# A change to a kernel

A Trainium2 kernel in raw Bass. Each change is traced through the code before it is run; then its result is given, and at the end why.

## The inputs

From the reference program:

~~~python
kernel_name = 'mk_adaln_attn_ffn_d1_seqx_r4_2db937'
~~~

The reference program's inputs, by name, type and shape:

~~~text
x: float32 [32, 64, 1024]
cond_128: float32 [32, 128]
fside_S_0: float32 [64]
L0_cond_W0: float32 [128, 128]
L0_cond_b0: float32 [128]
L0_cond_W1: float32 [128, 128]
L0_cond_b1: float32 [128]
L0_cond_W2: float32 [128, 8]
L0_cond_b2: float32 [8]
L0_cond_weight: float32 [8, 64, 64, 1]
L0_cond_bias_k: float32 [8, 64]
L0_attn_w_attn: float32 [3072, 1024]
L0_attn_w_proj: float32 [1024, 1024]
L0_attn_adapter_wte: float32 [10, 1024]
L0_attn_gating: float32 [1]
L0_cond2_weight: float32 [64, 16, 9]
L0_cond2_c_weight: float32 [64, 128]
L0_ffn_W_base: float32 [1024, 1024]
L0_ffn_b_base: float32 [1024]
L0_ffn_W_router: float32 [8, 1024]
L0_ffn_A: float32 [8, 16, 1024]
L0_ffn_B: float32 [8, 1024, 16]
~~~

## The kernel

This version passes the check below. Parts that the changes do not touch are left out, as marked.

~~~python
from contextlib import ExitStack
import numpy as np
import concourse.bass as bass
from concourse import mybir
F32 = mybir.dt.float32
F32R = mybir.dt.float32r
U32 = mybir.dt.uint32
ALU = mybir.AluOpType
ACT = mybir.ActivationFunctionType
AX = mybir.AxisListType.X
ds = bass.ds
P = 128
NB, NC, L = 32, 64, 1024
TOK = NB * NC
HD = 32
GH = P // HD
NG = L // P
UT = 512
NU = TOK // UT
UB = UT // NC
UP = UB // 2
# ... lines 22 to 27 stand in the diff
TAPS, CG = 9, 16
KW = NC + NA
SW = P
PH = 8
CONV = NC // CG
NF = L + NE * RANK + NE
HALF, KH = L // 2, KC // 2
NJ = NP // 2
NPROD = 7
# ... lines 37 to 39 left out
NPREP, PREP = 16, HALF // 2
HIDDEN = NE * RANK + NE
SCALE = 1.0 / float(np.sqrt(HD))
ASCALE = 1.0 / float(np.sqrt(L))
LORA_SCALE = 32 / RANK
HALF_SWAP = [(i + HD // 2) % HD for i in range(HD)]
Q_, K_, V_ = 0, 1, 2
# ... lines 47 to 54 left out
class Space:
    def __init__(self, nc, prefix, at):
        self.nc, self.prefix, self.at = nc, prefix, at
    def take(self, name, shape, dt=F32):
        t = self.nc.alloc_sbuf_tensor_at(f"{self.prefix}_{name}", shape, dt, offset=self.at)
        self.at += -(-int(np.prod(shape[1:])) * 4 // 32) * 32
        return t
def split_columns(t, widths):
    ends = np.cumsum(widths)
    return [t[:, int(e - w):int(e)] for w, e in zip(widths, ends)]
def mixing(nc, ctx, d, psum, z, z_f, z_raw, ctx_dram, aggb_dram, first_weights, places):
    wst, whi, wlo, whi_f, w_first, w_hi, w_lo = first_weights
# ... lines 67 to 69 left out
    def sem(name):
        return ctx.enter_context(nc.semaphore(name))
    sb = Space(nc, "m", tiny_at).take
# ... lines 73 to 78 left out
    ident = sb("ident", [NB, NB])
# ... lines 80 to 84 left out
    sb = Space(nc, "m", small_at).take
# ... lines 86 to 92 left out
    aggT = Space(nc, "m", aggT_at).take("aggT", [P, NP, 2, NC])
    NX = len(x_at)
    xbuf = [Space(nc, "m", at).take(f"x{j}", [P, L]) for j, at in enumerate(x_at)]
    aggb = [Space(nc, "m", at).take(f"aggb{u}", [P, UT]) for u, at in enumerate(aggb_at)]
    mlp_in = sem("m_mlp_in")
    consts = sem("m_consts")
# ... lines 99 to 102 left out
    cleared = sem("m_cleared")
# ... lines 104 to 123 left out
    NCONST = 5
# ... lines 125 to 127 left out
    def z_place(z, i, part):
        return z[:, i // UP, part, :, i % UP * P:(i % UP + 1) * P]
# ... lines 130 to 134 left out
    class Sync:
# ... lines 136 to 139 left out
        def load_w(sp, x):
            sp.dma_start(wst[:, :, x, :], d["wqkvT"][0][:, :, x, :]).then_inc(w_first[x], 16)
        def begin(sp):
            sp.dma_start(mlp[:], d["mlp"]).then_inc(mlp_in, 16)
            sp.dma_start(mix[:], d["mix"]).then_inc(consts, 16)
            sp.dma_start(fside[:], d["fside"]).then_inc(consts, 16)
            sp.dma_start(b2[:], d["b2"]).then_inc(consts, 16)
            sp.dma_start(ident[:], d["ident"][0:NB, 0:NB]).then_inc(consts, 16)
            sp.dma_start(biask[:], d["biask"]).then_inc(consts, 16)
            Sync.load_x(sp, 0)
            Sync.load_w(sp, K_)
# ... lines 151 to 160 left out
            Sync.load_w(sp, Q_)
    class Tensor:
        def begin(pe):
# ... lines 164 to 169 left out
            pe.wait_ge(consts, 16 * NCONST)
# ... lines 171 to 174 left out
            pe.matmul(turned_bank[:, 0:NB], att_wide[:].rearrange("b o k -> b (o k)"), ident[:], start=True, stop=True
# ... lines 176 to 179 left out
            for n in range(OB):
                for b in range(2):
                    mm = pe.matmul(agg_psum[n // 2][NC * b:NC * (b + 1), 256 * (n % 2):256 * (n % 2 + 1)],
                                   mixw[:, n * NC:(n + 1) * NC], att_sel[:, b, :, :].rearrange("p o i -> p (o i)"),
                                   start=True, stop=True)
                if n % 2:
                    mm.then_inc(agg_mm, 1)
# ... lines 187 to 190 left out
        def mix(pe, i):
# ... lines 192 to 195 left out
            for c in range(KC):
                mm = pe.matmul(slot_bank(i, c // 4)[:, (c % 4) * P:(c % 4 + 1) * P], xbuf[i % NX][:, c * P:(c + 1) * P],
                               aggT[:, i, :, :].rearrange("p b o -> p (b o)"), start=True, stop=True)
            mm.then_inc(z_mm, 1)
    class Scalar:
        def begin(act):
            for n, (h, b) in enumerate(((h0, b0), (h1, b1))):
# ... lines 203 to 207 left out
            act.activation(attT[:], turned_bank[0:NM, 0:NB], ACT.Copy).then_inc(attT_copied, 1)
            act.wait_ge(aggb_mm, 1)
            act.wait_ge(aggb_spread, 1)
            act.activation(aggb_rows[:], small_bank[0:NB, 256:256 + NC], ACT.Copy).then_inc(aggb_copied, 1)
            Scalar.weight_hi(act, K_)
            act.wait_ge(agg_mm, 1)
            act.wait_ge(cleared, 1)
            for i0, i1 in HALVES:
                for b in range(2):
                    agg_copy(lambda o, i: act.activation(o, i, ACT.Copy), 0, b, i0, i1).then_inc(agg_copied[0], 1)
                if i0 == 0:
                    act.wait_ge(aggb_wide, 1)
                    act.activation(aggb[0][:], turned_bank[:], ACT.Copy).then_inc(aggb_in[0], 16)
        def weight_hi(act, x):
            act.wait_ge(w_first[x], 16)
            act.activation(whi[:, :, x, :], wst[:, :, x, :], ACT.Copy).then_inc(w_hi[x], 1)
        def high(act, i):
            act.wait_ge(z_sum, i + 1)
            act.activation(z_place(z, i, 0), raw_place(i), ACT.Copy).then_inc(z_hi, 1)
    class Vector:
        def begin(dve):
            dve.memset(ones[:], 1.0).then_inc(ones_set, 1)
            dve.wait_ge(consts, 16 * NCONST)
# ... lines 231 to 235 left out
            dve.tensor_scalar(att[:], small_bank[0:NB, 128:128 + NM], stat[:, 0:1], None, ALU.subtract).then_inc(soft, 1)
# ... lines 237 to 251 left out
            dve.tensor_tensor(aggb_diag[:],
                              small_bank[0:UB, 256:256 + NC].rearrange("p (a o) -> p a o", a=1).broadcast_to([UB, UB, NC]),
                              ident[0:UB, 0:UB].rearrange("p (b a) -> p b a", a=1).broadcast_to([UB, UB, NC]), ALU.mult
                              ).then_inc(aggb_spread, 1)
            Vector.weight_lo(dve, K_)
            dve.wait_ge(agg_mm, 2)
            dve.wait_ge(cleared, 1)
# ... lines 259 to 261 left out
        def weight_lo(dve, x):
            dve.wait_ge(w_hi[x], 1)
            dve.tensor_tensor(wlo[:, :, x, :], wst[:, :, x, :], whi_f[:, :, x, :], ALU.subtract).then_inc(w_lo[x], 1)
        def add(dve, i):
# ... lines 266 to 268 left out
            if i % 2 == 0:
                dve.tensor_tensor(raw_place(i), psum[:, 0:1024].rearrange("p (c t) -> p c t", t=P),
                                  bias.broadcast_to([P, KC, P]), ALU.add).then_inc(z_sum, 1)
# ... lines 272 to 277 left out
        def low(dve, i):
            dve.wait_ge(z_hi, i + 1)
            dve.tensor_tensor(z_place(z, i, 1), raw_place(i), z_place(z_f, i, 0), ALU.subtract).then_inc(z_lo, 1)
    def clear(pool):
        pool.memset(aggT[:], 0.0).then_inc(cleared, 1)
    return (Sync, clear, Tensor, Scalar, Vector), ctx_out, z_mm, z_sum, z_lo
def program(nc, d, psum, z, zbase, y_dram, x1_dram, w_forms, ctx_dram, aggb_dram, weights, out):
    wst, whi, wlo, whi_f, w_first, w_in, w_hi, w_lo = weights
    bank = [psum[:, 512 * i:512 * (i + 1)] for i in range(8)]
    with ExitStack() as ctx:
        def sem(name):
            return ctx.enter_context(nc.semaphore(name))
        Z = 2 * KC * UT * 4
        FORM = 2 * KH * HALF * 4
        def at(name, place, shape, dt=F32):
            return Space(nc, "f", place).take(name, shape, dt)
        acts_at, staged_at = zbase + 2 * Z, zbase + NU * Z
        wide_at = staged_at + KC * 3 * P * 4
        spare_at = wide_at + FORM
        wform = [at(f"wform{i}", place, [P, 2, KH, HALF], F32R)
                 for i, place in enumerate([zbase + FORM * i for i in (0, 1, 2, 3, 6, 7)] + [wide_at])]
# ... lines 299 to 301 left out
        act_sum = [at(f"act_sum{f}", acts_at + 2 * PART * f + PART, [P, KH, P]) for f in range(8)]
        raw = at("raw", staged_at, [P, 2, KC, P])
        xt = [at("xt0", staged_at + 4 * PART, [P, L]), at("xt1", acts_at + 2 * PART * A21, [P, L])]
        s1 = at("s1", spare_at, [P, HALF])
        w12 = at("w12", spare_at + PART, [P, HALF])
        u2 = at("u2", spare_at + 2 * PART, [P, 2, HALF])
        assert spare_at + 4 * PART == staged_at + 3 * KC * 3 * P * 4
        prep_raw = at("prep_raw", staged_at, [P, NPROD, PREP])
        prep_lo = at("prep_lo", staged_at, [P, NPROD, PREP], F32R)
# ... lines 311 to 318 stand in the diff
        bbase = both.take("bbase", [P, L])
        toep = both.take("toep", [P, CONV, 2, P])
        iota = both.take("iota", [P, NE])
        x8 = both.take("x8", [P, 2 * CONV, L // PH + 1])
        attn = Space(nc, "a", both.at)
        sb = attn.take
        kbd = sb("kbd", [P, UB, KW])
        kbd_pad = sb("kbd_pad", [P, UB * (2 * 2 * NC - KW)])
# ... lines 327 to 333 stand in the diff
        gate = sb("gate", [P, 1])
        vT = sb("vT", [P, UT])
        vbd = sb("vbd", [P, UP, 2, 2, 2 * HD])
        prob = [sb(f"prob{t}", [P, 8, NC]) for t in range(2)]
        pT = [sb(f"pT{t}", [P, UP, P]) for t in range(2)]
        stat = sb("stat", [P, 2, 3, 8])
        aprob = sb("aprob", [P, UP, P], F32R)
# ... lines 341 to 352 stand in the diff
        pairs = Space(nc, "f", both.at)
        sb = pairs.take
        x1 = sb("x1", [P, 2, L])
        xn = sb("xn", [P, 2, L])
        loraB = sb("loraB", [P, 3, HALF])
        loraBlo = at("loraBlo", loraB.manual_sbuf_range[0], [P, 3, HALF], F32R)
        loraBhi = sb("loraBhi", [P, 3, HALF], F32R)
        wh = sb("wh", [P, KC, 2, HIDDEN])
        wh_both = at("wh_both", wh.manual_sbuf_range[0], [P, KC, 2, HIDDEN], F32R)
# ... lines 362 to 372 left out
        bS, bY, bQ, bK, bV = bank[0:4], bank[4], bank[5], bank[6], bank[7]
        bAT, bPT, bAD = bS[0], bS[1:3], bS[3]
        score_slots = psum[:, 0:GH * UP * SW].rearrange("p (h s c) -> p h s c", h=GH, c=SW)
        AKT, AVS = 2 * P, 3 * P
        AR = GH * NA
        bA, bC, bD, bB = bank[6], bank[5], bank[4], bank[7]
        prod_bank = (bA, bC, bD, bB, bA, bC, bB)
        bHT = psum[:, 2 * 512:4 * 512].rearrange("p (t n) -> p t n", t=2)
# ... lines 381 to 388 stand in the diff
        rot_step = sem("a_rot_step")
        vT_copied = sem("a_vT_copied")
        v_tr = sem("a_v_tr")
        vbd_set = sem("a_vbd_set")
        scores = sem("a_scores")
        masked = sem("a_masked")
        row_max = sem("a_row_max")
        shifted = sem("a_shifted")
# ... lines 397 to 411 left out
        akv_mm = sem("a_akv_mm")
        akv_copied = sem("a_akv_copied")
# ... lines 414 to 423 left out
        NCONST, NCLEAR, NFCONST = 10, 3, 3
# ... lines 425 to 431 left out
        prep_hi_out = sem("f_prep_hi_out")
# ... lines 433 to 472 left out
        parts, ctx_out, z_mm, z_sum, z_lo = mixing(
            nc, ctx, d, psum, z, z[:, :, :, :, :].bitcast(F32),
            [Space(nc, "f", zbase + u * Z + Z // 2).take(f"z_raw{u}", [P, KC, UT]) for u in range(NU)], ctx_dram, aggb_dram,
            (wst, whi, wlo, whi_f, w_first, w_hi, w_lo),
# ... lines 477 to 479 left out
        block = ctx.enter_context(nc.Block())
        def first(g, u):
            return isinstance(g, int) and g == 0 and u == 0
        def last(g):
            return isinstance(g, int) and g == NG - 1
        def refill(g, u):
            return u == NU - 1 and not last(g)
        def y_bank(m):
# ... lines 488 to 496 stand in the diff
            return psum[:, 2 * 512:4 * 512] if p == 1 else psum[:, 0:2 * 512]
        def plain(f):
            t, half = {A11: (0, 0), A12: (0, 1), A21: (1, 0), A22: (1, 1)}[f]
            return raw[:, t, KH * half:KH * (half + 1), :]
        def ffn(G):
            return G >= NJ
        def form_order(G):
            if ffn(G):
                return A11, A12, A22, A21, S1, S2, S4, S3
            return (A11, A22, S1, S2, A12, S4, S3) if G else (A11, S1, A22, A12, S2, S4, S3)
        def low_order(G):
            if ffn(G):
                return form_order(G)
            return (A11, A22, S1, A12, S2, S4, S3) if G else (A11, S1, A22, A12, S2, S4, S3)
        def form_count(order, f, G):
            return sum(len(order(i)) for i in range(G)) + order(G).index(f) + 1
        def x_of(G, t):
            return xn[:, t, :] if ffn(G) else xt[t][:]
        @block.sync
# ... lines 516 to 524 stand in the diff
            sp.wait_ge(z_mm, NP)
            for dst, src in ((iota, "iota"), (bbase, "bbase"), (toep, "toep")):
                sp.dma_start(dst[:], d[src]).then_inc(fconsts, 16)
            def store_y(g, u):
                sp.wait_ge(y_copied, NU * g + u + 1)
                sp.dma_start(y_dram[u * UP:(u + 1) * UP, :, ds(g, 1), :].rearrange("i p a t -> p i (a t)"),
# ... lines 531 to 538 stand in the diff
                    sp.dma_start(prep_raw[:, s0:s1 + 1:ds_, :],
                                 rows.rearrange("p (s n) -> p s n", s=2)[:, :, PREP * h:PREP * (h + 1)]).then_inc(prep_in, 16)
            def store_prep(k):
                gemm, c, h = prep_part(k)
                sp.wait_ge(prep_lo_set, 3 * (k + 1))
                for done, part, s0, s1, src in ((prep_lo_out, 1, 0, 7, prep_lo), (prep_hi_out, 0, 0, 5, prep_hi),
                                                (prep_hi_out, 0, 5, 7, prep_hi_two)):
                    sp.dma_start(w_forms[gemm, s0:s1, :, part, c, PREP * h:PREP * (h + 1)].rearrange("s p n -> p s n"),
                                 src[:].bitcast(F32)).then_inc(done, 16)
# ... lines 548 to 550 left out
            def load_y(G):
# ... lines 552 to 554 left out
                sp.wait_ge(y_out, 16 * (NU * (NG - 1) + G // 2 + 1))
# ... lines 556 to 570 left out
            def early(u):
                if u == 1:
                    sp.wait_ge(mm_done[V_], NU * (NG - 1) + 1)
                    load_form(0)
                    load_form(1)
                if u == 2:
                    sp.wait_ge(mm_done[V_], NU * (NG - 1) + 2)
                    load_form(2)
                    load_form(3)
                if u == NU - 1:
                    sp.wait_ge(mm_done[V_], NU * NG - 1)
                    sp.wait_ge(prep_hi_out, 32 * NPREP)
                    load_y(0)
                    load_x(0, 0)
                    load_x(0, 1)
            def unit_step(g, u):
                n = NU * g + u
# ... lines 588 to 594 stand in the diff
                    sp.wait_ge(mm_done[V_], NU * NG)
                    for i in range(4, NPROD):
# ... lines 597 to 608 stand in the diff
                else:
                    sp.wait_ge(row2_set, G + 1)
            def put_aside(G, t):
                row_ready(G, t)
                sp.dma_start(x1_dram[2 * G + t], x1[:, t, :]).then_inc(x1_out[t], 16)
            def spread(p):
                if p not in (2, 3):
                    load_ctx(p)
                sp.wait_ge(x1_out[p % 2], 16 * (p // 2 + 1))
# ... lines 618 to 627 left out
            for n in range(NG * NU):
                unit_step(n // NU, n % NU)
            def proj_group(G):
# ... lines 631 to 635 left out
                if G == 0:
                    store_y(NG - 1, NU - 1)
                    sp.wait_ge(y_out, 16 * NG * NU)
# ... lines 639 to 666 left out
                ffn_group(G)
            for part in range(2):
                cols = slice(HALF // 2 * part, HALF // 2 * (part + 1))
                sp.wait_ge(row2_set, 2 * NJ + part)
                sp.dma_start(out[NB - 2:NB].rearrange("b c (s n) -> (b c) s n", s=2)[:, :, cols],
                             x1[:, 1, :].rearrange("p (s n) -> p s n", s=2)[:, :, cols]).then_inc(stored[1], 16)
            sp.wait_ge(y_out, 16 * NG * NU)
            sp.wait_ge(stored[0], 16 * NJ)
            sp.wait_ge(stored[1], 16 * (NJ + 1))
# ... lines 676 to 682 stand in the diff
            pool.memset(vbd[:], 0.0).then_inc(cleared, 1)
            def add_bias(G, t):
                if G == NJ and t == 0:
                    pool.wait_ge(row1_set, 2)
                elif G == NJ:
                    pool.wait_ge(row2_set, 1)
                elif t == 0:
                    pool.wait_ge(x_in[0], 16 * G)
                    pool.wait_ge(row1_set, 2 * G - 1)
# ... lines 692 to 702 left out
        def _(pe):
            mix_tensor.begin(pe)
            def attend_scores(m, groups):
                pe.wait_ge(rotated[Q_], m + 1)
                pe.wait_ge(rotated[K_], m + 1)
# ... lines 708 to 712 left out
                for s in range(UP):
                    for b in range(2):
                        for h in range(GH):
                            rows = slice(HD * h, HD * (h + 1))
                            mm = pe.matmul(bS[h][NC * b:NC * b + NC, SW * s:SW * s + KW],
                                           qr[rows, (2 * s + b) * NC:(2 * s + b + 1) * NC],
                                           kbd[rows, 2 * s + b, :], start=True, stop=True)
                            if s == UP - 1 and b == 1 and h % 2:
                                mm.then_inc(scores, 1)
            def attend_transposes(m):
                pe.wait_ge(aprobs, 2 * m + 2)
                for i in range(UP):
                    tr = pe.transpose(bAT[:, i * P:(i + 1) * P], aprob[:, i, :].bitcast(F32),
                                      ident[:])
                tr.then_inc(a_tr, 1)
                wait(pe, pT_copied, 2 * m)
                for t, dst in enumerate(bPT):
                    pe.wait_ge(probs, 2 * m + t + 1)
                    for j in range(4):
                        tr = pe.transpose(dst[:, j * P:(j + 1) * P],
                                          prob[t][:, 2 * j:2 * j + 2, :].rearrange("p h k -> p (h k)"), ident[:])
                    tr.then_inc(p_tr, 1)
            def attend_values(m, groups):
# ... lines 736 to 742 left out
                for s in range(UP):
                    for b in range(2):
                        for hp in range(2):
                            mm = pe.matmul(y[2 * HD * hp:2 * HD * (hp + 1), (2 * s + b) * NC:(2 * s + b + 1) * NC],
                                           vbd[:, s, b, hp, :], pT[hp][:, s, NC * b:NC * b + NC],
                                           start=False, stop=True, skip_group_check=True)
                mm.then_inc(y_mm, 1)
            def turn_adapter(g):
                pe.wait_ge(akv_copied, g + 1)
                pe.matmul(bAD[:, AVS:AVS + P], asel[:], akv[:, P:2 * P], start=True, stop=True)
                pe.matmul(bAD[:, AKT:AKT + NA], akv[:, 0:P], afold[:], start=True, stop=True).then_inc(ak_tr, 1)
            def project_chunk(x, dst, g, u, c):
                if c == 0:
                    pe.wait_ge(w_lo[x], g + 1)
                if x == V_ and u == 0 and c == KC // 2:
                    turn_adapter(g)
                for i, (w, zs) in enumerate(split_passes(whi, wlo, z[:, u, 0, c, :], z[:, u, 1, c, :])):
                    mm = pe.matmul(dst, w[:, c, x, :], zs,
                                   start=(c == 0 and i == 0), stop=(c == KC - 1 and i == 2))
                if c == KC - 1:
                    mm.then_inc(mm_done[x], 1)
            def project_qkv(x, dst, g, u):
                for c in range(KC):
                    project_chunk(x, dst, g, u, c)
            def turn_values(m):
                pe.wait_ge(vT_copied, m + 1)
                for i in range(UP):
# ... lines 770 to 783 stand in the diff
                groups = g + 1 if u else g
                att = not first(g, u)
                if g == 0:
                    pe.wait_ge(z_lo, UP * (u + 1))
                if att:
                    attend_scores(n - 1, groups)
                    turn_values(n - 1)
                wait(pe, turned[K_], n)
                project_qkv(K_, bK, g, u)
                wait(pe, turned[Q_], n)
                project_qkv(Q_, bQ, g, u)
# ... lines 795 to 799 left out
                project_qkv(V_, bV, g, u)
                if att:
                    attend_values(n - 1, groups)
            def product(G, i):
# ... lines 804 to 821 left out
                for part in range(parts):
                    cols = slice(HALF // parts * part, HALF // parts * (part + 1))
                    for c in range(KH):
                        for n, (a, w) in enumerate(split_passes(act_hi[i], act_lo[i], 0, 1)):
                            mm = pe.matmul((prod_bank[i], bank[0])[part][:, cols], a[:, c, :], wform[i][:, w, c, cols],
                                           start=(i < 4 and c == 0 and n == 0), stop=(c == KH - 1 and n == 2),
                                           skip_group_check=True)
                    if part == parts - 1 or i == NPROD - 1:
                        mm.then_inc(prod, 1)
            def convolve(p):
                if p == 1:
                    pe.wait_ge(y_copied, NG * NU)
# ... lines 834 to 838 left out
                for b in range(2):
                    for g in range(CONV):
                        for j in range(2):
                            o = 512 * b + P * g
                            mm = pe.matmul(conv_banks(p)[:, o:o + P], x8[p % 2][:, CONV * b + g, j:j + P], toep[:, g, j, :],
                                           start=(j == 0), stop=(j == 1))
                    mm.then_inc(conv_mm, 1)
            def hidden(G):
# ... lines 847 to 852 left out
                for t, halves in enumerate(((A11, A12), (A21, A22))):
                    for half, f in enumerate(halves):
                        pe.wait_ge(act_set, form_count(low_order, f, G))
                        for c in range(KH):
# ... lines 857 to 859 left out
                            mm = pe.matmul(bHT[:, t, 0:HIDDEN], act_lo[f][:, c, :], w[:, 0, :],
                                           start=False, stop=(half == 1 and c == KH - 1), skip_group_check=True)
                mm.then_inc(hidden_mm, 1)
            def turn_hidden(G):
                j = G - NJ
                pe.wait_ge(hw_set, j + 1)
                for t in range(2):
                    tr = pe.transpose(bHT[:, t, HT:512], hw[:, t, :], ident[:])
                tr.then_inc(hw_tr, 1)
            def low_rank(G, dst, t, part):
                dsts = (dst[:, 0:HALF // 2], bank[0][:, HALF // 2:HALF]) if G == 2 * NJ - 1 and dst is bB else (dst[:],)
                for n, to in enumerate(dsts):
                    cols = slice(HALF // len(dsts) * n, HALF // len(dsts) * (n + 1))
                    for h, w in split_passes(hwThi, hwTlo, loraBhi, loraBlo):
                        mm = pe.matmul(to, h[:, t, :], w[:, part, cols], start=False, stop=True, skip_group_check=True)
                mm.then_inc(lora_mm, 1)
            def first_step():
# ... lines 877 to 881 left out
                for x, dst in ((K_, bK), (Q_, bQ), (V_, bV)):
                    for c in range(KC):
                        project_chunk(x, dst, 0, 0, c)
# ... lines 885 to 887 left out
                    if x == Q_:
                        project_adapter(0, 0)
            first_step()
            for n in range(1, NG * NU):
                unit_step(n // NU, n % NU)
            m = NG * NU - 1
            pe.wait_ge(turned[Q_], NG * NU)
            pe.wait_ge(turned[K_], NG * NU)
            attend_scores(m, NG)
# ... lines 897 to 899 left out
            pe.wait_ge(y_copied, NG * NU - 1)
            product(0, 2)
            pe.wait_ge(vbd_set, NG * NU)
# ... lines 903 to 905 left out
            pe.wait_ge(ashifted, NG * NU)
            attend_values(m, NG)
# ... lines 908 to 931 left out
                    pe.wait_ge(w12_set, G + 1)
                    low_rank(G, bB, 1, 1)
                product(G, 6)
            for G in range(1, 2 * NJ):
                group(G)
        @block.scalar
        def _(act):
            mix_scalar.begin(act)
# ... lines 940 to 948 stand in the diff
            for i in range(UP + 3, NP - 5):
                mix_scalar.high(act, i)
            def split_hi(x, g, n):
                act.wait_ge(w_in, 16 * g)
                wait(act, mm_done[x], n)
                if x != Q_:
                    wait(act, akv_mm, g)
                act.activation(whi[:, :, x, :], wst[:, :, x, :], ACT.Copy).then_inc(w_hi[x], 1)
# ... lines 957 to 962 left out
            def attend_copies(m):
                act.wait_ge(a_tr, m + 1)
                wait(act, y_mm, m)
                act.activation(aT[:], bAT[:], ACT.Copy).then_inc(aT_copied, 1)
                for t, src in enumerate(bPT):
                    act.wait_ge(p_tr, 2 * m + t + 1)
                    act.activation(pT[t][:].rearrange("p s q -> p (s q)"), src[:], ACT.Copy).then_inc(pT_copied, 1)
            def y_copy(m):
                act.wait_ge(y_mm, m + 1)
                wait(act, y_out, 16 * m)
                act.activation(ysb[:], y_bank(m)[:], ACT.Copy).then_inc(y_copied, 1)
            def prep_high(k):
                act.wait_ge(prep_in, 32 * (k + 1))
                wait(act, prep_hi_out, 32 * k)
                act.activation(prep_hi[:, 0:3, :], prep_raw[:, 0:3, :], ACT.Copy).then_inc(prep_hi_set, 1)
                act.wait_ge(prep_sum, 4 * (k + 1))
                act.activation(prep_hi[:, 3:5, :], prep_raw[:, 3:5, :], ACT.Copy).then_inc(prep_hi_set, 1)
                act.activation(prep_hi_two[:], prep_raw[:, 5:7, :], ACT.Copy).then_inc(prep_hi_set, 1)
            def high(G, f):
# ... lines 982 to 986 left out
                if f in (S1, S2, S4, S3):
                    act.wait_ge(act_summed, 4 * G + 1 + (S1, S2, S4, S3).index(f))
                    src = act_sum[f][:]
                else:
# ... lines 991 to 994 left out
                    src = plain(f)
                act.activation(act_hi[f][:], src, ACT.Copy).then_inc(act_hi_set, 1)
            def first_share(G):
                act.wait_ge(prod, NPROD * G + 1)
                wait(act, v2_set, G)
                act.activation(s1[:], bA[:], ACT.Copy).then_inc(s1_set, 1)
# ... lines 1001 to 1012 left out
            def unit_step(g, u):
                n = NU * g + u
                att = not first(g, u)
                if att:
                    attend_exp(n - 1)
                if refill(g, u):
                    split_hi(K_, g + 1, n + 1)
                if n == 0:
                    for i in range(NP - 5, NP - 2):
                        mix_scalar.high(act, i)
# ... lines 1023 to 1029 stand in the diff
                    attend_copies(n - 1)
                if refill(g, u):
                    split_hi(Q_, g + 1, n + 1)
                if u == 0:
                    act.wait_ge(ak_tr, g + 1)
                    wait(act, scores, 2 * n)
                    act.activation(kbd[:, :, NC:KW], bAD[:, AKT:AKT + NA].rearrange("p (b a) -> p b a", b=1)
                                   .broadcast_to([P, UB, NA]), ACT.Copy).then_inc(akbd_set, 1)
                if n == 0:
                    mix_scalar.high(act, NP - 1)
                if prep_at(n) is not None:
                    prep_high(prep_at(n))
                if n == NG * NU - 1:
                    for f in form_order(0)[:4]:
                        high(0, f)
                act.wait_ge(mm_done[V_], n + 1)
                wait(act, v_tr, n)
                act.activation(vT[:], bV[:], ACT.Copy).then_inc(vT_copied, 1)
                if refill(g, u):
                    split_hi(V_, g + 1, n + 1)
                if n == NG * NU - 1:
# ... lines 1051 to 1055 left out
                if n == 0:
                    act.wait_ge(cleared, NCLEAR)
                for b in range(2):
                    for h in range(2):
                        cp = act.activation(
                            vbd[NC * h:NC * (h + 1), :, b, :, HD * h:HD * (h + 1)],
                            bV[NC * b:NC * (b + 1), :].rearrange("p (s a h e) -> p s a h e", s=UP, a=2, h=2)[:, :, :, h, :],
                            ACT.Copy)
                cp.then_inc(vbd_set, 1)
            for n in range(NG * NU):
                unit_step(n // NU, n % NU)
            m = NG * NU - 1
# ... lines 1068 to 1074 left out
            def group(G):
                j = G - NJ
                high(G, S3)
                if ffn(G):
                    act.wait_ge(hidden_mm, j + 1)
                    wait(act, hw_set, j)
                    act.activation(hid[:], bHT[:, :, HIDDEN:2 * HIDDEN], ACT.Copy).then_inc(hid_lo, 1)
# ... lines 1082 to 1084 left out
                if ffn(G):
                    act.wait_ge(hw_tr, j + 1)
                    wait(act, lora_mm, 4 * j)
                    act.activation(hwThi[:], bHT[:, :, HT:512], ACT.Copy).then_inc(hwT_hi, 1)
# ... lines 1089 to 1093 left out
                if G == 2:
                    act.wait_ge(wh_in, 16)
                    act.activation(wh_both[:, :, 0, :], wh[:, :, 1, :], ACT.Copy).then_inc(wh_hi, 1)
                    act.wait_ge(lora_diff, 1)
                    act.activation(loraBhi[:], loraB[:], ACT.Copy).then_inc(lora_hi, 1)
            for G in range(1, 2 * NJ):
                group(G)
        @block.vector
        def _(dve):
            mix_vector.begin(dve)
            mix_vector.add(dve, 0)
            for i in range(1, UP):
                mix_vector.add(dve, i)
# ... lines 1107 to 1115 stand in the diff
                    mix_vector.low(dve, i - 1)
            def split_lo(x, g, n):
                dve.wait_ge(w_hi[x], g + 1)
                wait(dve, mm_done[x], n)
                if x != Q_:
                    wait(dve, akv_mm, g)
                dve.tensor_tensor(wlo[:, :, x, :], wst[:, :, x, :], whi_f[:, :, x, :], ALU.subtract
                                  ).then_inc(w_lo[x], 1)
            def rotate(x, src, dst, n, used, count):
                tab = [t[:].rearrange("p (a k) -> p a k", a=1).broadcast_to([P, UB, NC]) for t in (cosT, sinT)]
                i = 0 if x == K_ else 2
                dve.wait_ge(mm_done[x], n + 1)
                wait(dve, rotated[Q_ if x == K_ else K_], n if x == K_ else n + 1)
                for s, c in used:
                    wait(dve, s, c)
                dve.tensor_tensor(dst[:].rearrange("p (b k) -> p b k", k=NC),
                                  src[:].rearrange("p (b k) -> p b k", k=NC), tab[0], ALU.mult).then_inc(rot_step, 1)
                dve.stream_shuffle(rot[:], src[:], HALF_SWAP).then_inc(turned[x], 1)
# ... lines 1134 to 1137 left out
                if x == K_:
                    dve.tensor_tensor(kbd[:, :, 0:NC], dst[:].rearrange("p (b k) -> p b k", k=NC), r, ALU.add).then_inc(rotated[x], 1)
                else:
                    dve.tensor_tensor(dst[:], dst[:], rot[:], ALU.add).then_inc(rotated[x], 1)
            def attend_softmax(m):
                maskb = mask[:].rearrange("p (a b k) -> p a b k", a=1, b=1).broadcast_to([P, 2, UP, NC])
                def spread(t, k):
                    return stat[:, t, k, :].rearrange("p (a b) -> p a b", b=1).broadcast_to([P, 8, NC])
                def aspread(k):
                    return astat[:, k, :].rearrange("p (a b) -> p a b", b=1).broadcast_to([P, UP * GH, NA])
                for t in range(2):
# ... lines 1149 to 1155 left out
                    dve.tensor_tensor(prob[t][:], prob[t][:], spread(t, 0), ALU.subtract).then_inc(shifted, 1)
# ... lines 1157 to 1160 left out
                dve.tensor_tensor(atmp[:], asrc, aspread(0), ALU.subtract).then_inc(ashifted, 1)
# ... lines 1162 to 1173 left out
                dve.tensor_scalar(astat[:, 2, :], astat[:, 2, :], gate[:, 0:1], None, ALU.mult).then_inc(agated, 1)
# ... lines 1175 to 1182 left out
                dve.tensor_tensor(parts[:, 1], flat, parts[:, 0].bitcast(F32), ALU.subtract).then_inc(aprobs, 1)
                dve.tensor_copy(parts[:, 2], parts[:, 0].bitcast(F32)).then_inc(aprobs, 1)
            def prep_sums(k):
                dve.wait_ge(prep_in, 32 * (k + 1))
                part = prep_raw
                def take(dst, a, b, done):
                    wait(dve, prep_sum, done)
                    dve.tensor_tensor(part[:, dst, :], part[:, a, :], part[:, b, :], ALU.subtract).then_inc(prep_sum, 1)
                take(T3, B22, T1, 0)
                take(T1, T1, B11, 0)
                take(T2, B22, T1, 4 * k + 2)
                take(T4, B21, T2, 4 * k + 3)
            def prep_low(k):
                for n, (s0, s1_, hi) in enumerate(((0, 3, prep_hi[:, 0:3, :]), (3, 5, prep_hi[:, 3:5, :]),
# ... lines 1197 to 1199 left out
                    dve.tensor_tensor(prep_lo[:, s0:s1_, :], prep_raw[:, s0:s1_, :], hi.bitcast(F32), ALU.subtract
                                      ).then_inc(prep_lo_set, 1)
            def add_up(G, f):
# ... lines 1203 to 1210 left out
                elif f == S2:
                    dve.wait_ge(act_summed, 4 * G + 1)
                    ins = dve.tensor_tensor(act_sum[S2][:], act_sum[S1][:], plain(A11), ALU.subtract)
                elif f == S4:
                    dve.wait_ge(act_summed, 4 * G + 2)
                    ins = dve.tensor_tensor(act_sum[S4][:], plain(A12), act_sum[S2][:], ALU.subtract)
                else:
                    ins = dve.tensor_tensor(act_sum[S3][:], plain(A11), plain(A21), ALU.subtract)
                ins.then_inc(act_summed, 1)
            def low(G, f):
                dve.wait_ge(act_hi_set, form_count(form_order, f, G))
                src = act_sum[f][:] if f in (S1, S2, S4, S3) else plain(f)
                dve.tensor_tensor(act_lo[f][:], src, act_hi[f][:].bitcast(F32), ALU.subtract).then_inc(act_set, 1)
# ... lines 1224 to 1256 left out
            def out_half(G, t, half, src, other):
                if ffn(G):
# ... lines 1259 to 1261 left out
                    return dve.tensor_tensor(x1[:, t, HALF * half:HALF * (half + 1)], src[:], other, ALU.add)
# ... lines 1263 to 1266 left out
                return dve.tensor_tensor(x1[:, t, :].rearrange("p (q m) -> p m q", q=PH)[:, span, :],
                                         src.rearrange("p (m q) -> p m q", q=PH),
# ... lines 1269 to 1297 left out
            def router(G):
# ... lines 1299 to 1311 left out
                done(dve.tensor_tensor(rs[:, :, 0:1], top[:, :, 1:2], top[:, :, 0:1], ALU.subtract))
# ... lines 1313 to 1335 left out
            def split_hidden(G):
                dve.wait_ge(hwT_hi, G - NJ + 1)
                wait(dve, lora_mm, 4 * (G - NJ))
                dve.tensor_tensor(hwTlo[:], bHT[:, :, HT:512], hwThi[:].bitcast(F32), ALU.subtract).then_inc(hwT_set, 1)
# ... lines 1340 to 1346 left out
            def unit_step(g, u):
                n = NU * g + u
                if n == 0:
                    mix_on(UP + 1, UP + 2)
                    mix_vector.weight_lo(dve, Q_)
                    mix_on(UP + 2, UP + 4)
                    mix_vector.weight_lo(dve, V_)
                    mix_on(UP + 4, NP - 5)
                if n == 1:
                    dve.wait_ge(cleared, NCLEAR - 1)
                if not first(g, u):
                    attend_softmax(n - 1)
                rotate(K_, bK, kr, n, ((scores, 2 * n),), n)
                if n == 0:
                    mix_on(NP - 5, NP - 1)
                if prep_at(n) is not None:
                    prep_sums(prep_at(n))
                rotate(Q_, bQ, qr, n, ((scores, 2 * n),), n)
# ... lines 1365 to 1370 left out
                if refill(g, u):
                    split_lo(K_, g + 1, n + 1)
                    split_lo(Q_, g + 1, n + 1)
                    split_lo(V_, g + 1, n + 1)
                if u == 0:
                    dve.wait_ge(akbd_set, g + 1)
                    wait(dve, avbd_set, g)
                    dve.tensor_tensor(avs[:], bAD[:, AVS:AVS + P], amask[:], ALU.mult).then_inc(avs_set, 1)
                    dve.wait_ge(avs_set, g + 1)
                    dve.tensor_scalar(avh[:], avs[:], alow[:, 0:1], None, ALU.mult).then_inc(avh_set, 1)
                    dve.wait_ge(avh_set, g + 1)
                    wait(dve, y_mm, n)
                    dve.tensor_tensor(avbd[:], avs[:], avh[:].bitcast(F32), ALU.subtract).then_inc(avbd_set, 1)
                if prep_at(n) is not None:
                    prep_low(prep_at(n))
                if n == NG * NU - 1:
                    first_forms()
            for n in range(NG * NU):
                unit_step(n // NU, n % NU)
            attend_softmax(NG * NU - 1)
            def group(G):
# ... lines 1392 to 1448 left out
                else:
# ... lines 1450 to 1454 left out
                    for part in range(2):
                        cols = slice(HALF // 2 * part, HALF // 2 * (part + 1))
                        dve.wait_ge(prod, NPROD * G + 7 + part)
                        dve.wait_ge(u21_set, G + 1)
                        dve.tensor_tensor(x1[:, 1, :].rearrange("p (s n) -> p s n", s=2)[:, :, cols],
                                          (bB, bank[0])[part][:, cols].rearrange("p (s n) -> p s n", s=1)
                                          .broadcast_to([P, 2, HALF // 2]), u2[:, :, cols], ALU.add).then_inc(row2_set, 1)
                if G == 1:
                    dve.wait_ge(y_copied, NG * NU)
                    dve.memset(x8[1][0:P // 2, :, 0:1], 0.0).then_inc(edges, 1)
                    dve.memset(x8[1][P // 2:P, :, L // PH:L // PH + 1], 0.0).then_inc(edges, 1)
                if G == 2:
                    dve.wait_ge(lora_in, 16)
                    dve.tensor_tensor(loraB[:, 2, :], loraB[:, 0, :], loraB[:, 1, :], ALU.subtract).then_inc(lora_diff, 1)
                if G == 3:
                    dve.wait_ge(wh_hi, 1)
                    dve.tensor_tensor(wh_both[:, :, 1, :], wh[:, :, 1, :], wh_both[:, :, 0, :].bitcast(F32), ALU.subtract).then_inc(wh_lo, 1)
                    dve.wait_ge(lora_diff, 1)
                    dve.wait_ge(lora_hi, 1)
                    dve.tensor_tensor(loraBlo[:], loraB[:], loraBhi[:].bitcast(F32), ALU.subtract).then_inc(lora_lo, 1)
# ... lines 1475 to 1477 left out
def build(nc, d, out):
    y_dram = nc.dram_tensor("y_scratch", (NP, P, NG, P), F32).ap()
# ... lines 1480 to 1483 left out
    with ExitStack() as ctx:
        psum = ctx.enter_context(nc.psum_tensor("psum", [P, 8 * 512], F32))
        zbase = -(-nc.sbuf_base // 32) * 32
        z = ctx.enter_context(nc.sbuf_tensor("z", [P, NU, 2, KC, UT], F32R))
        wst = ctx.enter_context(nc.sbuf_tensor("w_st", [P, KC, 3, P], F32))
        whi = ctx.enter_context(nc.sbuf_tensor("w_hi", [P, KC, 3, P], F32R))
        wlo = ctx.enter_context(nc.sbuf_tensor("w_lo", [P, KC, 3, P], F32R))
        w_in = ctx.enter_context(nc.semaphore("w_in"))
        w_first = {x: ctx.enter_context(nc.semaphore(f"w_first{x}")) for x in (Q_, K_, V_)}
        w_his = {x: ctx.enter_context(nc.semaphore(f"w_hi_set{x}")) for x in (Q_, K_, V_)}
        w_los = {x: ctx.enter_context(nc.semaphore(f"w_lo_set{x}")) for x in (Q_, K_, V_)}
        weights = (wst, whi, wlo, whi[:, :, :, :].bitcast(F32), w_first, w_in, w_his, w_los)
        program(nc, d, psum, z, zbase, y_dram, x1_dram, w_forms, ctx_dram, aggb_dram, weights, out)
def constants():
    theta = (1.0 / 10000.0 ** (np.arange(0, HD, 2, dtype=np.float32) / HD)).astype(np.float32)
    angle = np.outer(np.arange(NC, dtype=np.float32), theta).astype(np.float32)
    cos = np.cos(angle).astype(np.float32).T
# ... lines 1501 to 1509 stand in the diff
        "sin": np.tile(np.concatenate([-sin, sin], 0), (GH, 1)),
        "mask": np.where(k <= q, 0.0, -1e30).astype(np.float32),
        "ident": np.eye(P, dtype=np.float32),
        "iota": np.tile(np.arange(NE, dtype=np.float32), (P, 1)),
    }
def layouts(v):
    w = v["L0_cond2_weight"]
    toep = np.zeros((P, CONV, 2, P), np.float32)
# ... lines 1518 to 1524 left out
    last = np.concatenate([v["L0_ffn_W_base"], v["L0_ffn_A"].reshape(NE * RANK, L), v["L0_ffn_W_router"]], 0)
    return {
        "x": v["x"],
        "mlp": np.concatenate([v["cond_128"].T, v["L0_cond_W0"], v["L0_cond_b0"][:, None], v["L0_cond_W1"],
                               v["L0_cond_b1"][:, None], v["L0_cond_W2"], v["L0_cond2_c_weight"].T], 1),
        "b2": v["L0_cond_b2"][None],
        "biask": v["L0_cond_bias_k"],
        "mix": np.concatenate([
# ... lines 1533 to 1539 stand in the diff
        "loraB": v["L0_ffn_B"].transpose(0, 2, 1).reshape(NE * RANK, L),
        "toep": toep,
        "bbase": np.broadcast_to(v["L0_ffn_b_base"], (P, L)),
        "fside": np.broadcast_to(v["fside_S_0"], (NB, NC)),
    }
def kernel(**inputs):
    import concourse.bacc as bacc
    from concourse.bass_utils import run_bass_kernel_spmd as run
    nc = bacc.Bacc("TRN2", target_bir_lowering=False, num_devices=1, dynamic_dma_scratch_size=DMA_RING)
    arrays, d = {}, {}
    for name, a in {**layouts({k: np.asarray(a) for k, a in inputs.items()}), **constants()}.items():
        a = np.ascontiguousarray(a)
        arrays[f"in_{name}"] = a
        d[name] = nc.dram_tensor(f"in_{name}", a.shape, mybir.dt.from_np(a.dtype), kind="ExternalInput").ap()
# ... lines 1554 to 1557 left out
~~~

## The check

Each version is built for the chip and then run in the instruction-level simulator with its race detector on. The run must end, and the outputs must be finite and agree with the reference within bounds. A version can fail by a data race, a semaphore race, a deadlock, NaN or inf, wrong values, a read of memory that it has not written, or a refusal by the build. The simulator fills memory that was never written with NaN and refuses most reads of bytes that still belong to an earlier tile. The race detector takes semaphore waits and drains, with what follows from them, as order. Queue order serves between TensorE's matmuls and transposes, except in the row-tile case below; on another engine it does not order a compute instruction's write after an earlier compute instruction's read, whatever the distance. It also counts as data races, when nothing orders them, two engines on one PSUM bank and 32-partition quadrant, reads included; two matmuls from different row tiles of one tiling mode into one bank and quadrant; and two Pool instructions in which different Q7 cores both read or both write the same 16 partitions, the cores being counted from each operand's start partition. A wait on an engine's compute instruction covers its earlier compute instructions. Most reads of SBUF or PSUM bytes last written under another tensor's name are refused, padding included.

## Change 1, to the kernel above

~~~diff
--- before.py
+++ after.py
@@ -22,6 +22,7 @@
 KC = L // P
 NP = NB // 2
 NA = 10
+AC, AP_ = 32, 4
 NE, RANK = 8, 16
 NM = 8
 OB = NC * NM // P
@@ -311,8 +312,7 @@
         prep_hi = at("prep_hi", staged_at + NPROD * PREP * 4, [P, 5, PREP], F32R)
         adapters_at = zbase + NU * Z + 3 * KC * 3 * P * 4
         adapters = Space(nc, "a", adapters_at)
-        wte2 = adapters.take("wte2", [P, KC * 2 * NA + P - 2 * NA], F32R)
-        wte2_parts = wte2[:, 0:KC * 2 * NA].rearrange("p (c b a) -> p c b a", b=2, a=NA)
+        wte = adapters.take("wte", [P, KC * NA + AC - NA])
         prep_hi_two = adapters.take("prep_hi_two", [P, 2, PREP], F32R)
         both = Space(nc, "", adapters.at)
         ident = both.take("ident", [P, P])
@@ -327,7 +327,6 @@
         qr = sb("qr", [P, UT])
         kr = sb("kr", [P, UT])
         rot = sb("rot", [P, UT])
-        wte = sb("wte", [P, KC, NA])
         cosT = sb("cos", [P, NC])
         sinT = sb("sin", [P, NC])
         mask = sb("mask", [P, NC])
@@ -341,12 +340,12 @@
         atmp = sb("atmp", [P, UP * GH, NA])
         astat = sb("astat", [P, 3, UP * GH])
         aT = sb("aT", [P, UT], F32R)
-        akv = sb("akv", [2 * NA, 2 * P])
+        akv = sb("akv", [AC * AP_, 2 * P])
         avbd = sb("avbd", [P, P], F32R)
         avs = sb("avs", [P, P])
         avh = sb("avh", [P, P], F32R)
-        asel = sb("asel", [2 * NA, P])
-        afold = sb("afold", [2 * NA, NA])
+        asel = sb("asel", [AC * AP_, P])
+        afold = sb("afold", [AC * AP_, NA])
         alow = sb("alow", [P, 1])
         amask = sb("amask", [P, P])
         ysb = sb("ysb", [P, UT])
@@ -381,8 +380,6 @@
         HT = 512 - P
         consts = sem("a_consts")
         cleared = sem("a_cleared")
-        wte_hi = sem("a_wte_hi")
-        wte_lo = sem("a_wte_lo")
         mm_done = {Q_: sem("a_q_mm"), K_: sem("a_k_mm"), V_: sem("a_v_mm")}
         turned = {Q_: sem("a_q_turned"), K_: sem("a_k_turned")}
         rotated = {Q_: sem("a_q_rotated"), K_: sem("a_k_rotated")}
@@ -488,9 +485,7 @@
             return bY if m < NG * NU - 1 else bS[3]
         def prep_at(n):
             g, u = n // NU, n % NU
-            if n == NG * NU - 2:
-                return NPREP - 1
-            return 2 * g + u - 1 if n > 0 and u < 2 else None
+            return 2 * g + u - 1 if u in (1, 2) else None
         def prep_part(k):
             return k // 8, k % 8 // 2, k % 2
         def conv_banks(p):
@@ -516,9 +511,9 @@
         def _(sp):
             mix_sync.begin(sp)
             mix_sync.load_x(sp, 4)
-            for dst, src in ((wte, "wteT"), (cosT, "cos"), (sinT, "sin"), (mask, "mask"), (ident, "ident"),
-                             (gate, "gate"), (asel, "asel"), (amask, "amask"), (afold, "afold"), (alow, "alow")):
-                sp.dma_start(dst[:], d[src]).then_inc(consts, 16)
+            for dst, src in ((wte[:, 0:KC * NA], "wteT"), (cosT[:], "cos"), (sinT[:], "sin"), (mask[:], "mask"), (ident[:], "ident"),
+                             (gate[:], "gate"), (asel[:], "asel"), (amask[:], "amask"), (afold[:], "afold"), (alow[:], "alow")):
+                sp.dma_start(dst, d[src]).then_inc(consts, 16)
             mix_sync.load_w(sp, V_)
             for i in range(5, NP):
                 mix_sync.load_x(sp, i)
@@ -531,8 +526,9 @@
                              ysb[:].rearrange("p (i t) -> p i t", i=UP)).then_inc(y_out, 16)
             def load_prep(k, first_use):
                 if first_use:
+                    sp.wait_ge(akv_mm, k // 2 + 1)
                     for x in (Q_, K_, V_):
-                        sp.wait_ge(w_lo[x], k // 2 + 1 if k == 0 else (k + 1) // 2 + 1)
+                        sp.wait_ge(w_lo[x], k // 2 + 1)
                 gemm, c, h = prep_part(k)
                 for r, (s0, s1, ds_) in enumerate(((B11, T1, 3), (B21, B22, 1))):
                     rows = (d["wprojT"][c + KH * r] if gemm == 0 else d["wffnT"][c + KH * r])[:, 0:L]
@@ -588,7 +584,13 @@
                 if n and prep_at(n - 1) is not None:
                     store_prep(prep_at(n - 1))
                 if prep_at(n) is not None:
-                    load_prep(prep_at(n), u == 0 or n == 1)
+                    load_prep(prep_at(n), u == 1)
+                if u == NU - 1 and not last(g):
+                    for x in (Q_, K_, V_):
+                        sp.wait_ge(w_lo[x], g + 1)
+                    sp.wait_ge(prep_hi_out, 32 * (prep_at(n - 1) + 1))
+                    sp.dma_start(wst[:], d["wqkvT"][ds(g + 1, 1)].rearrange("a p k x c -> p (a k) x c")
+                                 ).then_inc(w_in, 16)
                 if last(g):
                     early(u)
                 if n == NG * NU - 1:
@@ -597,12 +599,6 @@
                         load_form(i)
                 if not first(g, u):
                     store_y(*((g, u - 1) if u else (g - 1, NU - 1)))
-                if u == 2 and not last(g):
-                    for x in (Q_, K_, V_):
-                        sp.wait_ge(w_lo[x], g + 1)
-                    sp.wait_ge(prep_hi_out, 32 * (prep_at(n - 1) + 1))
-                    sp.dma_start(wst[:], d["wqkvT"][ds(g + 1, 1)].rearrange("a p k x c -> p (a k) x c")
-                                 ).then_inc(w_in, 16)
             def row_ready(G, t):
                 if t == 0:
                     sp.wait_ge(row1_set, 2 * G + 2)
@@ -676,7 +672,7 @@
         @block.gpsimd
         def _(pool):
             mix_clear(pool)
-            pool.memset(wte2[:].bitcast(F32), 0.0).then_inc(cleared, 1)
+            pool.memset(wte[:, KC * NA:], 0.0).then_inc(cleared, 1)
             pool.wait_ge(z_sum, 2 * UP)
             pool.memset(aprob[:].bitcast(F32), 0.0).then_inc(cleared, 1)
             pool.wait_ge(z_mm, NP)
@@ -770,14 +766,17 @@
                     tr = pe.transpose(bV[:, i * P:(i + 1) * P], vT[:, i * P:(i + 1) * P], ident[:])
                 tr.then_inc(v_tr, 1)
             def project_adapter(g, n):
-                pe.wait_ge(wte_lo, 1)
+                if g == 0:
+                    pe.wait_ge(consts, 16 * NCONST)
+                    pe.wait_ge(cleared, 1)
+                pe.wait_ge(w_lo[K_], g + 1)
                 pe.wait_ge(w_lo[V_], g + 1)
                 wait(pe, ashifted, n)
                 for c in range(KC):
-                    for i, w in enumerate((whi, wlo)):
-                        mm = pe.matmul(bAD[:, 0:2 * P], wte2[:, c * 2 * NA:c * 2 * NA + P],
-                                       w[:, c, K_:V_ + 1, :].rearrange("p x c -> p (x c)"),
-                                       start=(c == 0 and i == 0), stop=(c == KC - 1 and i == 1))
+                    part = c % AP_
+                    mm = pe.matmul(bAD[AC * part:AC * (part + 1), 0:2 * P], wte[:, c * NA:c * NA + AC],
+                                   wst[:, c, K_:V_ + 1, :].rearrange("p x c -> p (x c)"),
+                                   start=(c < AP_), stop=(c >= KC - AP_))
                 mm.then_inc(akv_mm, 1)
             def unit_step(g, u):
                 n = NU * g + u
@@ -940,9 +939,6 @@
             for i in range(UP):
                 mix_scalar.high(act, i)
             mix_scalar.weight_hi(act, Q_)
-            act.wait_ge(consts, 16 * NCONST)
-            act.wait_ge(cleared, 1)
-            act.activation(wte2_parts[:, :, 0, :], wte[:], ACT.Copy).then_inc(wte_hi, 1)
             for i in range(UP, UP + 3):
                 mix_scalar.high(act, i)
             mix_scalar.weight_hi(act, V_)
@@ -1023,7 +1019,7 @@
                 if u == 0:
                     act.wait_ge(akv_mm, g + 1)
                     wait(act, ak_tr, g)
-                    act.activation(akv[:], bAD[0:2 * NA, 0:2 * P], ACT.Copy).then_inc(akv_copied, 1)
+                    act.activation(akv[:], bAD[:, 0:2 * P], ACT.Copy).then_inc(akv_copied, 1)
                 if n == 0:
                     mix_scalar.high(act, NP - 2)
                 if att:
@@ -1107,9 +1103,7 @@
                 mix_vector.low(dve, i - 1)
             mix_vector.low(dve, UP - 1)
             mix_vector.add(dve, UP)
-            dve.wait_ge(wte_hi, 1)
-            dve.tensor_tensor(wte2_parts[:, :, 1, :], wte[:], wte2_parts[:, :, 0, :].bitcast(F32), ALU.subtract
-                              ).then_inc(wte_lo, 1)
+            dve.wait_ge(consts, 16 * NCONST)
             def mix_on(i0, i1):
                 for i in range(i0, i1):
                     mix_vector.add(dve, i)
@@ -1501,9 +1495,10 @@
     sin = np.sin(angle).astype(np.float32).T
     q, k = np.arange(P)[:, None] % NC, np.arange(NC)[None, :]
     row, part = np.arange(P) % (GH * NA), np.arange(P) // (GH * NA)
+    kv = np.arange(AC * AP_) % AC
     return {
-        "asel": ((row[None, :] % NA == np.arange(2 * NA)[:, None] % NA) & (part < 3)[None, :]).astype(np.float32),
-        "afold": np.tile(np.eye(NA, dtype=np.float32), (2, 1)),
+        "asel": ((row[None, :] % NA == kv[:, None]) & (part < 3)[None, :]).astype(np.float32),
+        "afold": (kv[:, None] == np.arange(NA)[None, :]).astype(np.float32),
         "alow": (part == 2)[:, None].astype(np.float32),
         "amask": ((row[:, None] // NA == np.arange(P)[None, :] // HD) & (part < 3)[:, None]).astype(np.float32),
         "cos": np.tile(np.concatenate([cos, cos], 0), (GH, 1)),
@@ -1533,7 +1528,7 @@
             v["L0_cond_weight"][..., 0].reshape(NM, OB, P // NM, NC).transpose(2, 0, 1, 3).reshape(P, OB * NC),
             np.repeat(np.eye(P // NM, dtype=np.float32), NM, 0)], 1),
         "wqkvT": v["L0_attn_w_attn"].reshape(3, NG, P, KC, P).transpose(1, 4, 3, 0, 2),
-        "wteT": v["L0_attn_adapter_wte"].reshape(NA, KC, P).transpose(2, 1, 0),
+        "wteT": v["L0_attn_adapter_wte"].reshape(NA, KC, P).transpose(2, 1, 0).reshape(P, KC * NA),
         "gate": np.broadcast_to(v["L0_attn_gating"], (P, 1)),
         "wprojT": v["L0_attn_w_proj"].T.reshape(KC, P, L),
         "wffnT": last.T.reshape(P, PH, NF).transpose(1, 0, 2),
~~~

### Trace

**1. The diff in order.**
- Constants: `AC, AP_ = 32, 4`.
- `adapters`: `wte2` (268 words, F32R) becomes `wte` (80 + 22 = 102 words, F32). The old `wte` leaves `attn`.
- `akv`, `asel`, `afold` grow from 20 to 128 partitions.
- Semaphores `wte_hi`, `wte_lo` go.
- `prep_at` now gives `2g+u-1` for u in (1, 2).
- Constant DMAs take APs; the first writes `wte[:, 0:80]`.
- `load_prep` waits for `akv_mm` and `w_lo` at `k // 2 + 1`.
- The `wst` reload moves from u == 2 to u == 3, ahead of `store_y`.
- The Pool memset covers `wte[:, 80:]`.
- `project_adapter` multiplies `wte` by raw `wst` into four 32-partition strips of `bAD`.
- The ScalarE copy to `akv` spans 128 partitions; the ScalarE and VectorE wte split goes; VectorE waits on `consts`.
- Host arrays `asel`, `afold`, `wteT` follow.

**2. Matmul shapes.** For c = 0 the stationary slice is `wte[:, 0:32]`, for c = 3 it is 30:62, and for c = 7 it is 70:102, the exact end. The moving slice `wst[:, c, K_:V_ + 1, :]` is 2 × 128 = 256 fp32 columns, under one bank. Outputs start at partitions 0, 32, 64 and 96, which are legal column tiles. Contraction is the full 128 rows, so there is one row tile and the row-tile rule is not met. Both operands are F32.

**3. Do the start flags clear a neighbour's sum?** c = 0..3 start strips 0..3 and c = 4..7 continue them. Four groups are open at once in bank 3, each in its own quadrant. The Trainium skill's PSUM page says that a first matmul clears its bank only on the quadrants written, and that groups in different quadrants are independent. Each strip therefore adds two chunks correctly. `AKT` and `AVS` lose their bits, but each is later written with `start=True`.

**4. What do rows 10..31 of a strip hold?** They are products with the next chunks' weights, or with the zeroed pad for c = 7. All 128 × 256 elements are written and finite. `asel` selects where `row % NA == kv`, with `kv = arange(128) % 32`, so only kv 0..9 of each strip counts and the four strips are summed. `afold` does the same. Zero times a finite value adds nothing, so the folded sum is the whole contraction over 1024.

**5. First read of `wte`.** The ten DMAs give `consts` 160 and the Pool memset gives `cleared` 1. PE has `pe.wait_ge(consts, 16 * NCONST)` and `pe.wait_ge(cleared, 1)` at g == 0. DMA and memset columns are disjoint. Both writes carry the name `wte`.

**6. Can another increment meet `cleared` >= 1?** The old ScalarE wait came before work that let `z_sum` reach 8, hence before the second memset. Now `cleared` may already be 2 when PE waits. All three increments are Pool memsets on one FIFO queue, so any value of at least 1 implies the first; a wait on an engine's compute instruction covers its earlier compute instructions. `dve.wait_ge(cleared, NCLEAR - 1)` has the same form. Not a race.

**7. Removed waits.** VectorE used to inherit `consts` through `wte_hi` and now waits itself before it reads `cosT`, `mask`, `gate`. PE inherited it through `wte_lo`; its direct wait in `project_adapter(0, 0)` precedes the attention transposes that use `ident`. The printed ScalarE code reads none of these constants. The aprob memset waits for `z_sum` 8; the `low` calls of `mix_on` before it wait for later `z_hi` values than the removed handshake implied.

Could the VectorE wait hang? SP issues the constants right after `load_x(sp, 4)`, which feeds the sum that VectorE has just finished, so nothing later is needed.

**8. `wst` now has a PE reader; who overwrites it?** `prep_raw` (7168 bytes) and `prep_hi` (5120) cover exactly the 12288 bytes at `staged_at`, where `wst` appears to lie. For g = 0, `load_prep(0, True)` at n = 1 waits for `akv_mm` 1; for g = 3, k = 6 waits for 4; for g = 7, k = 14 waits for 8. That increment sits on the last adapter matmul, so all reads are finished. `load_prep(2g + 1)`, the reload and the `prep_hi` writes (through `prep_in`) follow from there.

**9. Is `wst` whole when PE reads it?** At g >= 1 the reload writes all of `wst` in one DMA. ScalarE waits for `w_in`, VectorE for `w_hi`, and PE for `w_lo[K_]` and `w_lo[V_]` at g + 1. At g = 0 the same chain starts from `w_first`. The last writer's name is `wst` again.

**10. Reload against the prep stores.** At u = 3, `store_prep(2g + 1)` is issued, then `prep_hi_out` 32 × (2g + 2) is awaited. `prep_lo` shares these bytes too; a wait on `prep_lo_out` is not printed (lines 548 to 550 are left out). The sequence store, wait, reload is the one formerly at u = 2, merely a unit later, so this change does not decide that ordering and the point stays with the unseen lines.

**11. Does the later reload deadlock?** At u = 3 ScalarE blocks in `split_hi(K_)` on `w_in`. SP needs `prep_lo_set` 3 × (2g + 2), from VectorE's unit u = 2, which needs ScalarE's `prep_high` of unit 2. SP's preceding `store_y` at u = 2 needs the y of m = 4g + 1, computed in PE's unit 2. The `store_y` that needs unit 3 now comes after the reload. No cycle is printed.

At u = 2, `load_prep` needs only unit 1's low parts. The k sequence is 0, 1 | 2, 3 | ... | 14, 15, with 15 at n = 30 as before. `store_prep(15)` precedes `early(3)`, which waits for 512.

**12. Addresses.** `adapters` shrinks from 1088 to 416 bytes, and `attn` after `rot` moves down another 320. The later `pairs` tensors overlay it: `wh` at 28672..37376 newly touches `asel` (37152..37664), last read by `turn_adapter(7)` near n = 28, while `wh` already covers `aprob` and `aT`, which are used through m = 31. `x1` still covers only `kbd` and its pad (8192 bytes). The mixing places are left out, so their overlap with the shifted, now 128-partition, `asel` cannot be checked.

**13. Copy to `akv`.** ScalarE waits for `akv_mm` g + 1 and `ak_tr` g, then reads the 128 × 256 block; PE next writes `bAD` after `akv_copied`. No bank conflict follows.

**14. Weighing.** No fault appears in the printed lines. The riskiest new access is PE's read of raw `wst`, closed by `sp.wait_ge(akv_mm, k // 2 + 1)` on the overwrite side and the two `w_lo` waits on the read side. Remaining doubt lies in the unseen places and in how the check views four open groups in one bank. The forecast is a pass.

Verdict before the run: it passes the check (chance of passing: 87 in 100).

### Result

The version passed the check. It also gave the right result on a Trainium2 chip.

## Why change 1 passed

A near version deadlocked:

~~~text
DeadlockException: Deadlock detected!
simulate(): machine quiescent with 7 timeline(s) still parked — deadlock:
  Core 0: ACT waits for SP, SP waits for ACT.
  Core 0: ACT is stuck at I-8812 (EventSemaphore, just before kernel.py:952): w_in (Sem100) is 0 and must be >= 16. SP I-263 (DMACopy, kernel.py:600) would add 16, but comes 3 instructions after I-258, where SP is stuck; 6 more instructions would add to it.
  Core 0: SP is stuck at I-258 (DMACopy, kernel.py:525): a_y_copied (Sem152) is 2 and must be >= 3. ACT I-8833 (Activation, kernel.py:969) would add 1, but comes 13 instructions after I-8812, where ACT is stuck; 29 more instructions would add to it.
[cut]
~~~

From that version to this one:

~~~diff
--- before.py
+++ after.py
@@ -586,4 +586,10 @@
                 if prep_at(n) is not None:
                     load_prep(prep_at(n), u == 1)
+                if u == NU - 1 and not last(g):
+                    for x in (Q_, K_, V_):
+                        sp.wait_ge(w_lo[x], g + 1)
+                    sp.wait_ge(prep_hi_out, 32 * (prep_at(n - 1) + 1))
+                    sp.dma_start(wst[:], d["wqkvT"][ds(g + 1, 1)].rearrange("a p k x c -> p (a k) x c")
+                                 ).then_inc(w_in, 16)
                 if last(g):
                     early(u)
@@ -594,10 +600,4 @@
                 if not first(g, u):
                     store_y(*((g, u - 1) if u else (g - 1, NU - 1)))
-                if u == NU - 1 and not last(g):
-                    for x in (Q_, K_, V_):
-                        sp.wait_ge(w_lo[x], g + 1)
-                    sp.wait_ge(prep_hi_out, 32 * (prep_at(n - 1) + 1))
-                    sp.dma_start(wst[:], d["wqkvT"][ds(g + 1, 1)].rearrange("a p k x c -> p (a k) x c")
-                                 ).then_inc(w_in, 16)
             def row_ready(G, t):
                 if t == 0:
~~~

The place most easily broken is the moved reload of `wst` at `u == NU - 1`. There ScalarE runs `split_hi(K_, g + 1, n + 1)` early in its unit, and that begins with `act.wait_ge(w_in, 16 * g)`. Only SP's reload raises `w_in`.

In the near version the reload follows `store_y(g, 2)`. At n = 3 SP waits there for `y_copied` 3, while ScalarE waits for `w_in` 16. The message names both sides: ACT I-8812 has `w_in` at 0, and the SP DMA that would add 16 comes 3 instructions after I-258. SP I-258 has `a_y_copied` at 2, and I-8833, which would make it 3, comes 13 instructions after I-8812. Each waits for an increment behind the other's wait, so nothing moves.

This version puts the reload before `store_y(*((g, u - 1) if u else (g - 1, NU - 1)))`. The reload then needs `w_lo` at g + 1 and `prep_hi_out` at 32 × (2g + 2), the first from work before unit u = 3, the second from `store_prep(2g + 1)`, which SP issues earlier in the same unit and whose printed wait, `prep_lo_set`, needs only work up to unit u = 2. The earlier `store_y(g, 1)` needs `y_copied` 4g + 2; at g = 0 that is the 2 already reached in the message.

The deciding rule, that each queue runs past a wait only once it is met, shows in the code's order and the message.

The trace in hindsight. Step 11 decided it: "The store_y that needs unit 3 now comes after the reload." That is the order the near version reverses. No step's conclusion proved false, but two details are wrong. In step 4 the zeroed pad is reached not only by c = 7: the slices 50:82 of c = 5 and 60:92 of c = 6 also run past column 80. In step 12 the 1088 and 416 bytes are those of `wte2` and `wte`, not of all of `adapters`, which also holds `prep_hi_two`; the shift of 672 bytes is the same.

ScalarE's call of `y_copy` in its unit is left out; step 11 spoke of PE's unit 2, and the message's value 2 supplies the copies. Step 14 instead named the read of raw `wst` as riskiest.

Steps 10 and 12 rested on left-out lines: the wait on `prep_lo_out` and the mixing places. The pass settles those for the simulator, and with them the four open groups in bank 3 of steps 3 and 14. The right result on the chip agrees, though the message pins none of them individually.

To carry over. When a DMA that refills a buffer is moved to a later unit of an issuing queue, list the waits ahead of it on that queue and check that none needs an increment the consumer makes only after its own wait for the refill.
